# A change to a kernel

A Trainium2 kernel in Tile. Each change is traced through the code before it is run; then its result is given, and at the end why.

## The inputs

From the reference program:

~~~python
kernel_name = 'mk_conv_attn_hybrid_d2_conv_nchw256_2a61af'
~~~

The reference program's inputs, by name, type and shape:

~~~text
x: float32 [8, 256, 32, 32]
L0_conv_norm1_w: float32 [256]
L0_conv_norm1_b: float32 [256]
L0_conv_norm2_w: float32 [256]
L0_conv_norm2_b: float32 [256]
L0_conv_gamma1: float32 [256, 1, 1]
L0_conv_gamma2: float32 [256, 1, 1]
L0_conv_qkv_w: float32 [512, 256]
L0_conv_qkv_g: float32 [512]
L0_conv_qkv_b: float32 [512]
L0_conv_qkv_m: float32 [512]
L0_conv_qkv_v: float32 [512]
L0_conv_pe_w: float32 [256, 1, 3, 3]
L0_conv_pe_g: float32 [256]
L0_conv_pe_b: float32 [256]
L0_conv_pe_m: float32 [256]
L0_conv_pe_v: float32 [256]
L0_conv_proj_w: float32 [256, 256]
L0_conv_proj_g: float32 [256]
L0_conv_proj_b: float32 [256]
L0_conv_proj_m: float32 [256]
L0_conv_proj_v: float32 [256]
L0_conv_pi_w: float32 [1024, 256]
L0_conv_dw_w: float32 [1024, 1, 3, 3]
L0_conv_fft_p: float32 [256, 1, 1, 8, 5]
L0_conv_po_w: float32 [256, 512]
L1_attn_WQ: float32 [256, 256]
L1_attn_WK: float32 [256, 256]
L1_attn_WV: float32 [256, 256]
L1_ffn_Wr: float32 [256, 8]
L1_ffn_br: float32 [8]
L1_ffn_W1: float32 [8, 256, 256]
L1_ffn_b1: float32 [8, 256]
L1_ffn_g1: float32 [8, 256]
L1_ffn_be1: float32 [8, 256]
L1_ffn_m1: float32 [8, 256]
L1_ffn_v1: float32 [8, 256]
L1_ffn_W2: float32 [8, 256, 256]
L1_ffn_b2: float32 [8, 256]
L1_ffn_g2: float32 [8, 256]
L1_ffn_be2: float32 [8, 256]
L1_ffn_m2: float32 [8, 256]
L1_ffn_v2: float32 [8, 256]
L1_ffn_Wo: float32 [8, 256, 256]
L1_ffn_bo: float32 [8, 256]
~~~

## The kernel

This version passes the check below. Parts that the changes do not touch are left out, as marked.

~~~python
import math
from contextlib import ExitStack
import concourse.bass as bass
import concourse.tile as tile
from concourse import mybir
from concourse.masks import make_identity
from concourse._compat import with_exitstack
F32 = mybir.dt.float32
F32R = mybir.dt.float32r
BF16 = mybir.dt.bfloat16
AF = mybir.ActivationFunctionType
ALU = mybir.AluOpType
AX = mybir.AxisListType
PSUM = bass.MemoryType.PSUM
DRAM = bass.MemoryType.DRAM
P = 128
B, C, H, W = 8, 256, 32, 32
N = H * W
HALF = 512
KC = C // P
NH, KD, HD = 4, 32, 64
HID = 2 * C
NE = 8
PS = 8
NT = N // P
QC = 256
LIMIT = 1e25
BAND = PS * W
BN_EPS = 1e-5
RMS_EPS = 1e-6
LN_EPS = 1e-5
A_EPS = 1e-9
MOE_EPS = 1e-3
_VEC = [
    ("n1w", 2), ("n1b", 2), ("n2w", 2), ("n2b", 2), ("gam1", 2), ("gam2", 2),
    ("qkv_g", 4), ("qkv_b", 4), ("qkv_m", 4), ("qkv_v", 4),
    ("pe_g", 2), ("pe_b", 2), ("pe_m", 2), ("pe_v", 2),
    ("proj_g", 2), ("proj_b", 2), ("proj_m", 2), ("proj_v", 2),
    ("pe_w", 18), ("dw_w", 72),
    ("b1", 16), ("g1", 16), ("be1", 16), ("m1", 16), ("v1", 16),
    ("b2", 16), ("g2", 16), ("be2", 16), ("m2", 16), ("v2", 16),
    ("bo", 16),
]
_VOFF = {}
_n = 0
for _name, _w in _VEC:
    _VOFF[_name] = (_n, _w)
    _n += _w
NVEC = _n
class InOrder:
    def __init__(self, tc, engine):
        self._tc, self._engine = tc, engine
    def __getattr__(self, name):
        method = getattr(self._engine, name)
        def call(*args, **kwargs):
            return self._tc.keep_in_program_order(method(*args, **kwargs))
        return call
@with_exitstack
def conv_attn_hybrid_kernel(
    ctx: ExitStack,
    tc: tile.TileContext,
    x: bass.AP,
    vecs: bass.AP,
    qkv_wT: bass.AP,
    proj_wT: bass.AP,
    pi_wT: bass.AP,
    po_wT: bass.AP,
    fft_pT: bass.AP,
    wqT: bass.AP,
    wkT: bass.AP,
    wvT: bass.AP,
    wr: bass.AP,
    br: bass.AP,
    w1: bass.AP,
    w2: bass.AP,
    wo: bass.AP,
    c_dft: bass.AP,
    c_idft: bass.AP,
    c_sel: bass.AP,
    out: bass.AP,
):
    nc = tc.nc
    xv = x.rearrange("b (k p) h w -> b p k (h w)", p=P)
    ov = out.rearrange("b (k p) h w -> b p k (h w)", p=P)
    const = ctx.enter_context(tc.tile_pool(name="const", bufs=1))
    dram = ctx.enter_context(tc.tile_pool(name="dram", bufs=1, space=DRAM))
    small = ctx.enter_context(tc.tile_pool(name="small", bufs=4))
    vec = const.tile([P, NVEC], F32, name="vec")
    nc.sync.dma_start(vec, vecs)
    def col(name, i=0, n=1):
        o, w = _VOFF[name]
        assert i + n <= w
        return vec[:, o + i : o + i + n]
    def cols(name):
        return col(name, 0, _VOFF[name][1])
    ident = const.tile([P, P], F32, name="ident")
    make_identity(nc, ident)
    mean_c = const.tile([P, P], F32, name="mean_c")
    nc.gpsimd.memset(mean_c, 1.0 / C)
    def const_col(val, name):
        c = const.tile([P, 1], F32, tag=name, name=name)
        nc.gpsimd.memset(c, val)
        return c
    eps_bn = const_col(BN_EPS, "eps_bn")
    eps_rms = const_col(RMS_EPS, "eps_rms")
    eps_ln = const_col(LN_EPS, "eps_ln")
    eps_moe = const_col(MOE_EPS, "eps_moe")
    def bn_fold(g, b, m, v, eps, name, extra=None):
        n = _VOFF[g][1]
        s = const.tile([P, n], F32, tag=f"{name}_s", name=f"{name}_s")
        o = const.tile([P, n], F32, tag=f"{name}_o", name=f"{name}_o")
        nc.scalar.activation(s, cols(v), AF.Sqrt, bias=eps)
        nc.vector.reciprocal(s, s)
        nc.vector.tensor_mul(s, s, cols(g))
        if extra is None:
            nc.vector.tensor_mul(o, cols(m), s)
            nc.vector.tensor_sub(o, cols(b), o)
        else:
            nc.vector.tensor_sub(o, cols(extra), cols(m))
            nc.vector.tensor_mul(o, o, s)
            nc.vector.tensor_add(o, o, cols(b))
        return s, o
    def transpose_rows(p, width, pT, q0, ps_t):
        nj = width // P
        for j0 in range(0, nj, 4):
            jn = min(4, nj - j0)
            tp = ps_t.tile([P, 4, P], F32, tag="tp", name="tp")
            for j in range(jn):
                nc.tensor.transpose(tp[:, j, :], p[:, (j0 + j) * P : (j0 + j + 1) * P], ident)
            nc.scalar.copy(pT[:, j0 : j0 + jn, q0 : q0 + P], tp[:, :jn, :])
    t_d = [dram.tile([P, KC, N], F32, tag=f"td{b}", name=f"td{b}") for b in range(B)]
    def layer0_shifted():
        with ExitStack() as l0:
            wpool = l0.enter_context(tc.tile_pool(name="w0g", bufs=1))
            one = l0.enter_context(tc.tile_pool(name="one0g", bufs=1))
            two = l0.enter_context(tc.tile_pool(name="two0g", bufs=2))
            ps_s = l0.enter_context(tc.tile_pool(name="ps_s0g", bufs=2, space=PSUM))
            ps_t = l0.enter_context(tc.tile_pool(name="ps_t0g", bufs=2, space=PSUM))
            ps_m = l0.enter_context(tc.tile_pool(name="ps_m0g", bufs=2, space=PSUM))
            t = [None] * B
            def load_x(b):
                t[b] = two.tile([P, KC, N], F32, tag="t", name="t")
                nc.sync.dma_start(t[b], xv[b])
            load_x(0)
            qkvw = wpool.tile([P, KC, 2 * C], F32, name="qkvw")
            nc.sync.dma_start(qkvw, qkv_wT.rearrange("(k p) o -> p k o", p=P))
            projw = wpool.tile([P, KC, C], F32, name="projw")
            nc.sync.dma_start(projw, proj_wT.rearrange("(k p) o -> p k o", p=P))
            piw = wpool.tile([P, KC, 2 * HID], F32, name="piw")
            nc.sync.dma_start(piw, pi_wT.rearrange("(k p) o -> p k o", p=P))
            pow_ = wpool.tile([P, HID // P, C], F32, name="pow_")
            nc.sync.dma_start(pow_, po_wT.rearrange("(k p) o -> p k o", p=P))
            dft = wpool.tile([P, P], F32, name="dft")
            nc.sync.dma_start(dft, c_dft)
            idft = wpool.tile([P, P], F32, name="idft")
# ... lines 156 to 158 left out
            filt = wpool.tile([P, 2, C], F32, name="filt")
            with tc.tile_pool(name="fsetg", bufs=1) as fset:
                sel = fset.tile([nf, P], F32, name="sel")
                nc.sync.dma_start(sel, c_sel)
                fp = fset.tile([nf, C], F32, name="fp")
                nc.sync.dma_start(fp, fft_pT)
                fps = ps_m.tile([P, HALF], F32, tag="mm", name="fps")
# ... lines 166 to 175 left out
            def padded(name):
                p = one.tile([P, H + 2, W + 2], F32, tag=name, name=name)
                nc.gpsimd.memset(p, 0.0)
                return p
            vpad = [padded(f"vpad{i}") for i in range(KC)]
            hpad = [padded(f"hpad{i}") for i in range(2)]
            def interior(p, h):
                r = H // 2
                return p[:, 1 + h * r : 1 + (h + 1) * r, 1 : 1 + W]
            def dwconv(dst, p, wname, g):
                d3 = dst.rearrange("p (h w) -> p h w", w=W)
                for k in range(9):
                    src = p[:, k // 3 : k // 3 + H, k % 3 : k % 3 + W]
                    wk = col(wname, 9 * g + k)
                    if k == 0:
                        nc.vector.tensor_scalar_mul(d3, src, wk)
                    else:
                        nc.vector.scalar_tensor_tensor(d3, src, wk, d3, ALU.mult, ALU.add)
            def rms_norm(b, wname, bname):
                xn = one.tile([P, KC, N], F32, tag="xn", name="xn")
                for h in range(2):
                    hs = slice(h * HALF, (h + 1) * HALF)
                    sq = two.tile([P, KC, HALF], F32, tag="sq", name="sq", bufs=1)
                    for k in range(KC):
                        nc.gpsimd.tensor_mul(sq[:, k, :], t[b][:, k, hs], t[b][:, k, hs])
                    ms = ps_m.tile([P, HALF], F32, tag="mm", name="ms")
                    for k in range(KC):
                        nc.tensor.matmul(ms, mean_c, sq[:, k, :], start=(k == 0), stop=(k == KC - 1))
                    r = two.tile([P, HALF], F32, tag="r", name="r", bufs=1)
# ... lines 205 to 212 left out
            def conv1x1(ps, w, o0, src, hs):
                for k in range(KC):
                    nc.tensor.matmul(
                        ps, w[:, k, o0 : o0 + P], src[:, k, hs], start=(k == 0), stop=(k == KC - 1)
                    )
            def attention(b):
                xn = rms_norm(b, "n1w", "n1b")
                qk = one.tile([P, 2, N], F32, tag="qk", name="qk")
                o = one.tile([P, KC, N], F32, tag="o", name="o")
                for g in range(4):
                    for h in range(2):
                        hs = slice(h * HALF, (h + 1) * HALF)
                        pq = ps_m.tile([P, HALF], F32, tag="mm", name="pq")
                        conv1x1(pq, qkvw, g * P, xn, hs)
                        dst = qk[:, g, hs] if g < 2 else o[:, g - 2, hs]
                        nc.scalar.activation(
                            dst, pq, AF.Identity, bias=qkv_o[:, g : g + 1], scale=qkv_s[:, g : g + 1]
# ... lines 230 to 232 left out
                vT = one.tile([P, NT, C], F32, tag="vT", name="vT")
                for g in range(KC):
                    for j0 in range(0, NT, 4):
                        tp = ps_t.tile([P, 4, P], F32, tag="tp", name="tpv")
# ... lines 237 to 245 left out
                for hd in range(NH):
                    kp = slice(hd * KD, (hd + 1) * KD)
                    vp = slice((hd % 2) * HD, (hd % 2 + 1) * HD)
                    for qc in range(N // QC):
                        pT = two.tile([P, NT, QC], F32, tag="pT", name="pT")
                        for qt in range(QC // P):
                            q0 = qc * QC + qt * P
                            s = ps_s.tile([P, N], F32, tag="s", name="s")
# ... lines 254 to 258 left out
                            nm = small.tile([P, 1], F32, tag="nm", name="nm")
                            nc.vector.tensor_reduce(nm, s, AX.X, ALU.max, negate=True)
                            pr = two.tile([P, N], F32, tag="pr", name="pr")
                            sm = small.tile([P, 1], F32, tag="sm", name="sm")
                            nc.scalar.activation(pr, s, AF.Exp, bias=nm, accum_out=sm)
                            rs = small.tile([P, 1], F32, tag="rs", name="rs")
# ... lines 265 to 267 left out
                        po = ps_m.tile([P, HALF], F32, tag="mm", name="po")
# ... lines 269 to 279 left out
                for g in range(KC):
                    for h in range(2):
                        hs = slice(h * HALF, (h + 1) * HALF)
                        pp = ps_m.tile([P, HALF], F32, tag="mm", name="pp")
                        conv1x1(pp, projw, g * P, o, hs)
                        a = two.tile([P, HALF], F32, tag="ev", name="a")
# ... lines 286 to 289 left out
            def ffn(b):
                xn = rms_norm(b, "n2w", "n2b")
                yield
                ng = HID // P
                hid = []
                for g in range(ng):
                    halves = []
                    for side in range(2):
                        og = side * ng + g
                        pad = hpad[side]
                        for h in range(2):
                            hs = slice(h * HALF, (h + 1) * HALF)
                            ph = ps_m.tile([P, HALF], F32, tag="mm", name="ph")
                            conv1x1(ph, piw, og * P, xn, hs)
                            nc.scalar.copy(interior(pad, h), ph.rearrange("p (h w) -> p h w", w=W))
                        dst = two.tile([P, N], F32, tag="conv", name="conv", bufs=3)
# ... lines 306 to 308 left out
                    act = two.tile([P, N], F32, tag="hid", name="hid", bufs=ng)
                    blocks = act.rearrange("p (n k r c) -> p k n r c", r=PS, k=2, c=W // 2)
                    for k in range(2):
                        nc.scalar.activation(blocks[:, k], halves[0][:, k], AF.Gelu)
                        nc.gpsimd.tensor_mul(blocks[:, k], blocks[:, k], halves[1][:, k])
                    hid.append(act)
                for n in range(H // PS):
                    pz = ps_m.tile([P, 2, C], F32, tag="mm", name="pz")
                    for k in range(2):
                        for g in range(ng):
                            nc.tensor.matmul(
                                pz[:, k, :], hid[g][:, (2 * n + k) * P : (2 * n + k + 1) * P], pow_[:, g, :], start=(g == 0), stop=(g == ng - 1)
                            )
                    z = two.tile([P, 2, C], F32, tag="ev", name="zf")
                    nc.scalar.copy(z, pz)
                    pf = ps_m.tile([P, 2, C], F32, tag="mm", name="pf")
                    nc.tensor.matmul(pf, dft, z, start=True, stop=True)
                    gf = two.tile([P, 2, C], F32, tag="gf", name="gf")
                    nc.vector.tensor_mul(gf, pf, filt)
                    py = ps_m.tile([P, KC, PS, 2, W // 2], F32, tag="mm", name="py")
# ... lines 329 to 339 left out
            for _ in attention(0):
                pass
            for b in range(B):
                steps = ffn(b)
# ... lines 344 to 346 left out
                for _ in steps:
                    pass
                nc.sync.dma_start(t_d[b], t[b])
                if b + 2 < B:
                    load_x(b + 2)
    keep = ctx.enter_context(tc.tile_pool(name="keep", bufs=1))
    pe, act, dve, pool = (InOrder(tc, e) for e in (nc.tensor, nc.scalar, nc.vector, nc.gpsimd))
    t = [None] * B
    with ExitStack() as l0:
        wpool = l0.enter_context(tc.tile_pool(name="w0", bufs=1))
        one = l0.enter_context(tc.tile_pool(name="one0", bufs=1))
        two = l0.enter_context(tc.tile_pool(name="two0", bufs=2))
        ps_s = l0.enter_context(tc.tile_pool(name="ps_s0", bufs=2, space=PSUM))
        ps_o = l0.enter_context(tc.tile_pool(name="ps_o0", bufs=1, space=PSUM))
        ps_m = l0.enter_context(tc.tile_pool(name="ps_m0", bufs=2, space=PSUM))
        def load_x(b):
            t[b] = two.tile([P, KC, N], F32, tag="t", name="t", bufs=3)
            nc.sync.dma_start(t[b], xv[b])
        load_x(0)
        qkvw = wpool.tile([P, KC, 2 * C], F32, name="qkvw")
        nc.sync.dma_start(qkvw, qkv_wT.rearrange("(k p) o -> p k o", p=P))
        projw = wpool.tile([P, KC, C], F32, name="projw")
        nc.sync.dma_start(projw, proj_wT.rearrange("(k p) o -> p k o", p=P))
        piw = wpool.tile([P, KC, 2 * HID], F32, name="piw")
        nc.sync.dma_start(piw, pi_wT.rearrange("(k p) o -> p k o", p=P))
        pow_ = wpool.tile([P, HID // P, C], F32, name="pow_")
        nc.sync.dma_start(pow_, po_wT.rearrange("(k p) o -> p k o", p=P))
        dft = wpool.tile([P, P], F32, name="dft")
        nc.sync.dma_start(dft, c_dft)
        idft = wpool.tile([P, P], F32, name="idft")
# ... lines 377 to 379 left out
        filt = wpool.tile([P, 2, C], F32, name="filt")
        with tc.tile_pool(name="fset", bufs=1) as fset:
            sel = fset.tile([nf, P], F32, name="sel")
            nc.sync.dma_start(sel, c_sel)
            fp = fset.tile([nf, C], F32, name="fp")
            nc.sync.dma_start(fp, fft_pT)
            fps = ps_m.tile([P, HALF], F32, tag="mm", name="fps")
# ... lines 387 to 389 left out
        def through(w, bname, n, name):
            ps = ps_m.tile([P, HALF], F32, tag="mm", name="thr")
            for g in range(n):
                for k in range(KC):
                    nc.tensor.matmul(
                        ps[:, g : g + 1], w[:, k, g * P : (g + 1) * P], col(bname, k), start=(k == 0), stop=(k == KC - 1)
                    )
            r = const.tile([P, n], F32, tag=name, name=name)
            nc.vector.tensor_copy(r, ps[:, :n])
            return r
# ... lines 400 to 402 left out
        ones = const.tile([P, P], F32, name="ones")
        nc.gpsimd.memset(ones, 1.0)
        diag = one.tile([P, 4, P], F32, tag="full", name="diag")
        sps = ps_m.tile([P, 4, P], F32, tag="mm", name="sps")
# ... lines 407 to 414 left out
        pe_w = const.tile([P, KC, 9], F32, name="pe_w")
# ... lines 416 to 419 left out
        nc.vector.tensor_mul(proj_o, proj_o, cols("gam1"))
        ng = HID // P
        pi_o = through(piw, "n2b", 2 * ng, "pi_o")
        dw_w = cols("dw_w").rearrange("p (g k) -> p g k", k=9)
        dw_o = const.tile([P, 2 * ng], F32, name="dw_o")
        nc.vector.tensor_mul(dw_o, pi_o, dw_w[:, :, 4])
        pick_r = wpool.tile([P, NH // 2, P], F32R, name="pick_r")
        pickr = one.tile([P, NH, HD], F32, tag="full", name="pickr")
# ... lines 428 to 434 left out
        pick_n = wpool.tile([2 * nq, nq, P], F32R, name="pick_n")
        pickn = one.tile([2 * nq, nq, P], F32, tag="full", name="pickn")
# ... lines 437 to 443 left out
        mhalf = const.tile([P, nq], F32, name="mhalf")
        nc.gpsimd.memset(mhalf, -0.5)
        accs = keep.tile([P, 2, B, N // QC], F32, name="accs")
        def padded(name):
            p = one.tile([P, H + 2, W + 2], F32, tag=name, name=name)
            nc.gpsimd.memset(p, 0.0)
            return p
        vpad = [padded(f"vpad{i}") for i in range(KC)]
        hpad = [padded(f"hpad{i}") for i in range(2)]
        def interior(p, h):
            r = H // 2
            return p[:, 1 + h * r : 1 + (h + 1) * r, 1 : 1 + W]
        def rows(ap):
            return ap.rearrange("p (h w) -> p h w", w=W)
        def tap(dst, p, w, k):
            src = p[:, k // 3 : k // 3 + H, k % 3 : k % 3 + W]
            dve.scalar_tensor_tensor(rows(dst), src, w[:, k : k + 1], rows(dst), ALU.mult, ALU.add)
        OTHERS = (0, 1, 2, 3, 5, 6, 7, 8)
        def rms_norm(b, wname, xn):
            for h in range(2):
                sq = one.tile([P, KC, HALF], F32, tag="full", name="sq")
                act.activation(sq, t[b][:, :, h * HALF : (h + 1) * HALF], AF.Square)
                ms = ps_m.tile([P, nq], F32, tag="mm", name="ms")
# ... lines 467 to 471 left out
                y = small.tile([P, nq], F32, tag="y", name="y")
                act.activation(y, ms, AF.Identity, bias=eps_rms)
                r = small.tile([P, 2, nq], F32, tag="r", name="r")
                a = small.tile([P, nq], F32, tag="a", name="a")
                pool.tensor_tensor(a, y, mhalf, ALU.pow)
                pool.tensor_mul(y, y, a)
                pool.tensor_mul(y, y, a)
                pool.tensor_scalar(y, y, -0.5, 1.5, ALU.mult, ALU.add)
                pool.tensor_mul(a, a, y)
                pool.tensor_copy(r[:, 0, :].bitcast(F32R), a)
                pool.tensor_sub(r[:, 1, :].bitcast(F32R), a, r[:, 0, :])
                yield 2.0
                tr = ps_m.tile([2 * nq, P], F32, tag="mm", name="tr")
                pe.transpose(tr, r.rearrange("p a b -> p (a b)"), ident)
                rT = small.tile([2 * nq, P], F32R, tag="rT", name="rT", bufs=2)
                act.copy(rT, tr)
                yield 0.2
                rb = ps_m.tile([P, HALF], F32, tag="mm", name="rbn")
# ... lines 490 to 492 left out
                for k in range(KC):
                    dve.scalar_tensor_tensor(xn[:, k, hs], t[b][:, k, hs], col(wname, k), rb, ALU.mult, ALU.mult)
                yield 1.0
        def conv1x1(ps, w, o0, src, hs):
            for k in range(KC):
                pe.matmul(
                    ps, w[:, k, o0 : o0 + P], src[:, k, hs], start=(k == 0), stop=(k == KC - 1)
                )
# ... lines 501 to 503 left out
        def qkv_group(b, g, take):
            for h in range(2):
                hs = slice(h * HALF, (h + 1) * HALF)
                pq = ps_m.tile([P, HALF], F32, tag="mm", name="pq")
                conv1x1(pq, qkvw, g * P, att[b]["xn"], hs)
                take(hs, pq)
                yield 1.7
        def queries_keys(b):
            att[b] = {"xn": one.tile([P, KC, N], F32, tag="xn", name="xn")}
            yield from rms_norm(b, "n1w", att[b]["xn"])
            for g in range(2):
                hi = one.tile([P, N], F32R, tag=f"hi{g}", name="hi")
                lo = one.tile([P, N], F32, tag=f"lo{g}", name="lo")
                bias = qkv_o[:, g : g + 1]
                def take(hs, pq):
                    act.activation(hi[:, hs], pq, AF.Identity, bias=bias)
                    dve.scalar_tensor_tensor(lo[:, hs], pq, bias, hi[:, hs].bitcast(F32), ALU.add, ALU.subtract)
                yield from qkv_group(b, g, take)
                att[b][g] = (hi, lo)
        def stack(b):
            for g in range(2):
                hi, lo = att[b][g]
                name = ("qst", "kst")[g]
                att[b][name] = st = one.tile([P, NH, N], F32R, tag=name, name=name)
                for r in range(4):
                    src = (hi, lo, hi, lo)[r] if g == 0 else (hi, hi, lo, lo)[r]
                    for hd in range(NH):
                        nc.sync.dma_start(
                            st[r * KD : (r + 1) * KD, hd, :].bitcast(F32), src[hd * KD : (hd + 1) * KD, :].bitcast(F32)
                        )
        def values(b):
            vT = att[b]["vT"] = one.tile([P, NT, C], F32, tag="vT", name="vT")
            for g in range(KC):
                full = one.tile([P, N], F32, tag="full", name="vfull")
                def take(hs, pq):
                    act.activation(full[:, hs], pq, AF.Identity, bias=qkv_o[:, 2 + g : 3 + g])
                yield from qkv_group(b, 2 + g, take)
                pool.tensor_copy(vpad[g][:, 1 : 1 + H, 1 : 1 + W], rows(full))
                for j0 in range(0, NT, 4):
                    tp = ps_m.tile([P, 4, P], F32, tag="mm", name="tpv")
# ... lines 544 to 547 left out
        def v_conv(b):
            o = att[b]["o"] = one.tile([P, KC, N], F32, tag="o", name="o")
            for g in range(KC):
                mid = vpad[g][:, 1 : 1 + H, 1 : 1 + W]
                act.activation(rows(o[:, g, :]), mid, AF.Identity, bias=pe_o[:, g : g + 1], scale=pe_w[:, g, 4:5])
            for g in range(KC):
                for k in OTHERS:
                    tap(o[:, g, :], vpad[g], pe_w[:, g, :], k)
                    yield 1.3
        def attend(b):
            qst, kst, vT = (att[b][n] for n in ("qst", "kst", "vT"))
            nj = NT
            todo = []
            def product(po, sm, j, pT):
                for hd in range(NH):
                    pe.matmul(
                        po[hd % 2 * HD : (hd % 2 + 1) * HD, hd // 2, :],
                        vT[:, j, hd * HD : (hd + 1) * HD],
                        pT[:, hd, :],
                        start=(j == 0 and hd < 2),
                        stop=(j == nj - 1 and hd >= 2),
                    )
                for hd in range(NH):
                    pe.matmul(
                        sm[hd * KD : (hd + 1) * KD, :], ones[:, :KD], pT[:, hd, :], start=(j == 0), stop=(j == nj - 1)
                    )
            def close(c, po, sm):
                pu = two.tile([P, NH // 2, QC], F32, tag="ev", name="pu", bufs=3)
                act.copy(pu, po)
                ss = two.tile([P, QC], F32, tag="ss", name="ss", bufs=1)
                act.activation(ss, sm, AF.Copy, accum_out=accs[:, 0, b, c : c + 1])
                r = two.tile([P, QC], F32, tag="sr", name="sr", bufs=1)
                rh = two.tile([P, QC], F32R, tag="rh", name="rh", bufs=1)
                rl = two.tile([P, QC], F32R, tag="rl", name="rl", bufs=1)
                qs = slice(c * QC, (c + 1) * QC)
                def invert():
                    dve.reciprocal(r, ss)
                def split():
                    act.activation(rh, r, AF.Copy, accum_out=accs[:, 1, b, c : c + 1])
                    pool.tensor_sub(rl, r, rh.bitcast(F32))
                def spread():
                    rb = ps_m.tile([P, NH // 2, QC], F32, tag="mm", name="rb")
                    for pair in range(NH // 2):
                        pe.matmul(rb[:, pair, :], pick_r[:, pair, :], rh, start=True, stop=False)
                        pe.matmul(rb[:, pair, :], pick_r[:, pair, :], rl, start=False, stop=True)
                    o = att[b]["o"][:, :, qs]
                    dve.tensor_mul(pu, pu, rb)
                    dve.tensor_add(o, o, pu)
                return [None, invert, split, None, spread]
            def later():
                if todo:
                    step = todo.pop(0)
                    if step:
                        step()
            late = None
            for c in range(N // QC):
                qs = slice(c * QC, (c + 1) * QC)
                po = ps_o.tile([P, NH // 2, QC], F32, tag="po", name="po")
                sm = ps_o.tile([P, QC], F32, tag="sm", name="sums")
                for j in range(nj):
                    ks = slice(j * P, (j + 1) * P)
                    s = ps_s.tile([P, NH, QC], F32, tag="s", name="s")
                    for hd in range(NH):
                        pe.matmul(s[:, hd, :], kst[:, hd, ks], qst[:, hd, qs], start=True, stop=True)
                    pT = two.tile([P, NH, QC], F32, tag="pT", name="pT")
                    act.activation(pT, s, AF.Exp)
                    if late:
                        product(*late[:4])
                        if late[2] == nj - 1:
                            todo = close(c - 1, *late[:2])
                    late = (po, sm, j, pT)
                    later()
                    yield 1.75
            product(*late)
            todo = close(c, po, sm)
            att[b]["rest"] = todo
            yield 1.3
        def finish(b):
            for step in att[b]["rest"]:
                if step:
                    step()
                    yield 1.0
        def project(b):
            for h in range(2):
                hs = slice(h * HALF, (h + 1) * HALF)
                for g in range(KC):
                    pp = ps_m.tile([P, HALF], F32, tag="mm", name="pp")
                    conv1x1(pp, projw, g * P, att[b]["o"], hs)
                    a = two.tile([P, HALF], F32, tag="ev", name="a", bufs=3)
                    act.activation(
                        a, pp, AF.Identity, bias=proj_o[:, g : g + 1], scale=proj_s[:, g : g + 1]
                    )
                    pool.tensor_add(t[b][:, g, hs], t[b][:, g, hs], a)
                    yield 1.7
        def norm2(b):
            xn2[b] = one.tile([P, KC, N], F32, tag="xn2", name="xn2")
            yield from rms_norm(b, "n2w", xn2[b])
        def open_group(b, n):
            pad = hpad[n % 2]
            if n < ng:
                dst = two.tile([P, N], F32, tag="hid", name="x1", bufs=ng + 1)
            else:
                dst = two.tile([P, N], F32, tag="conv", name="conv", bufs=3)
            for h in range(2):
                hs = slice(h * HALF, (h + 1) * HALF)
                ph = ps_m.tile([P, HALF], F32, tag="mm", name="ph")
                conv1x1(ph, piw, n * P, xn2[b], hs)
                act.activation(interior(pad, h), rows(ph), AF.Identity, bias=pi_o[:, n : n + 1])
                act.activation(dst[:, hs], ph, AF.Identity, bias=dw_o[:, n : n + 1], scale=dw_w[:, n, 4:5])
            return pad, dst
        def hidden(b, lead):
            cur = None
            for i, us in enumerate(lead):
                if i == 11:
                    cur = open_group(b, 0)
                yield us
            if cur is None:
                cur = open_group(b, 0)
            hid = hid_of[b] = {"h": [], "out": [], "done": 0, "gelu": False}
            for n in range(2 * ng):
                pad, dst = cur
                for i, k in enumerate(OTHERS):
                    if i == 3 and n + 1 < 2 * ng:
                        if n + 2 == 2 * ng:
                            gelu(b)
                        cur = open_group(b, n + 1)
                    tap(dst, pad, dw_w[:, n, :], k)
                    yield 1.3
                hid["h"].append(dst)
                gate(b)
        def gate(b):
            hid = hid_of[b]
            if hid["gelu"]:
                while ng + hid["done"] < len(hid["h"]):
                    g = hid["done"]
                    prod = two.tile([P, N], F32, tag="hid", name="hid", bufs=ng + 1)
                    blocks = prod.rearrange("p (n k r c) -> p k n r c", r=PS, k=2, c=W // 2)
                    a, b2 = (hid["h"][j].rearrange("p (n r k c) -> p k n r c", r=PS, k=2, c=W // 2) for j in (g, ng + g))
                    for k in range(2):
                        pool.tensor_mul(blocks[:, k], a[:, k], b2[:, k])
                    hid["out"].append(prod)
                    hid["done"] += 1
        def gelu(b):
            hid = hid_of[b]
            if hid["gelu"]:
                return
            assert len(hid["h"]) >= ng
            for g in range(ng):
                act.activation(hid["h"][g], hid["h"][g], AF.Gelu)
            hid["gelu"] = True
            gate(b)
        def spectrum(b):
            hid = hid_of[b]["out"]
            nb = H // PS
            def first(n):
                pz = ps_s.tile([P, 2, C], F32, tag="s", name="pz")
                for k in range(2):
                    for g in range(ng):
                        blk = hid[g][:, (2 * n + k) * P : (2 * n + k + 1) * P]
                        pe.matmul(pz[:, k, :], blk, pow_[:, g, :], start=(g == 0), stop=(g == ng - 1))
                z = two.tile([P, 2, C], F32, tag="ev", name="zf", bufs=3)
                act.copy(z, pz)
                return z
            def second(z):
                pf = ps_m.tile([P, 2, C], F32, tag="mm", name="pf")
                pe.matmul(pf, dft, z, start=True, stop=True)
                gf = two.tile([P, 2, C], F32, tag="ev", name="gf", bufs=3)
                dve.tensor_mul(gf, pf, filt)
                return gf
            def third(n, gf):
                py = ps_o.tile([P, KC, PS, 2, W // 2], F32, tag="po", name="py")
                for g in range(KC):
                    for k in range(2):
                        pe.matmul(py[:, g, :, k, :], gf[:, k, g * P : (g + 1) * P], idft, start=True, stop=True)
                for g in range(KC):
                    tb = t[b][:, g, n * BAND : (n + 1) * BAND]
                    dve.scalar_tensor_tensor(
                        tb, py[:, g].rearrange("p r k c -> p (r k c)"), col("gam2", g), tb, ALU.mult, ALU.add
                    )
            z, gf = {}, {}
            for n in range(nb + 2):
                if n < nb:
                    z[n] = first(n)
                    yield 3.5
                if 1 <= n <= nb:
                    gf[n - 1] = second(z.pop(n - 1))
                    yield 0.9
                if n >= 2:
                    third(n - 2, gf.pop(n - 2))
                    yield 0.9
            nc.sync.dma_start(t_d[b], t[b])
            if b + 3 < B:
                load_x(b + 3)
        def together(main, side, ratio):
            a = s = 0.0
            for us in main:
                a += us
                while side is not None and s < ratio * a:
                    step = next(side, None)
                    if step is None:
                        side = None
                    else:
                        s += step
            for _ in side or ():
                pass
        def weave(main, side, every):
            for n, us in enumerate(main):
                yield us
                if n % every == every - 1:
                    step = next(side, None)
                    if step is not None:
                        yield step
            yield from side
        def none():
            yield from ()
        def between(i):
            if i >= 1:
                gelu(i - 1)
            if i + 1 < B:
                stack(i + 1)
                yield from weave(values(i + 1), finish(i), 1)
            else:
                yield from finish(i)
            yield from project(i)
            yield from weave(spectrum(i - 1) if i >= 1 else none(), norm2(i), 2)
        for _ in queries_keys(0):
            pass
        stack(0)
        for _ in values(0):
            pass
        load_x(2)
        for i in range(B):
            main = weave(attend(i), queries_keys(i + 1) if i + 1 < B else none(), 2)
            side = v_conv(i) if i == 0 else hidden(i - 1, v_conv(i))
            together(main, side, 0.5 if i == 0 else 1.2)
            for _ in between(i):
                pass
        for _ in hidden(B - 1, ()):
            pass
        gelu(B - 1)
        for _ in spectrum(B - 1):
            pass
        good = const.tile([P, 2 * B * N // QC], F32, name="good")
        nc.vector.tensor_scalar(good, accs.rearrange("p a b c -> p (a b c)"), LIMIT, None, ALU.is_le)
        nc.vector.tensor_reduce(good[:, 0:1], good, AX.X, ALU.min)
        votes = ps_m.tile([1, 1], F32, tag="mm", name="votes")
        nc.tensor.matmul(votes, good[:, 0:1], ones[:, 0:1], start=True, stop=True)
        bad = keep.tile([1, 1], mybir.dt.int32, name="bad")
        nc.vector.tensor_scalar(bad, votes, P - 0.5, None, ALU.is_lt)
    with tc.If(nc.values_load(bad[0:1, 0:1]) > 0):
        layer0_shifted()
    resid = ctx.enter_context(tc.tile_pool(name="resid", bufs=1))
    for b in range(B):
        t[b] = resid.tile([P, KC, N], F32, tag=f"t{b}", name=f"t{b}")
        nc.sync.dma_start(t[b], t_d[b])
    zpool = ctx.enter_context(tc.tile_pool(name="z", bufs=1))
    wm = ctx.enter_context(tc.tile_pool(name="wm", bufs=1))
    z = [zpool.tile([P, KC, N], F32, tag=f"z{b}", name=f"z{b}") for b in range(B)]
    wrs = wm.tile([P, KC, NE], F32, name="wrs")
    nc.sync.dma_start(wrs, wr.rearrange("(k p) e -> p k e", p=P))
    brs = wm.tile([1, NE], F32, name="brs")
    nc.sync.dma_start(brs, br)
    ones1 = wm.tile([1, P], F32, name="ones1")
    nc.gpsimd.memset(ones1, 1.0)
    wT = wm.tile([NE, N], F32, name="wT")
    def layer_norm(b, work, ps_m):
        for h in range(2):
            hs = slice(h * HALF, (h + 1) * HALF)
            mu = ps_m.tile([P, HALF], F32, tag="mm", name="mu")
            for k in range(KC):
                nc.tensor.matmul(mu, mean_c, t[b][:, k, hs], start=(k == 0), stop=(k == KC - 1))
            sq = work.tile([P, KC, HALF], F32, tag="sq", name="sq")
            for k in range(KC):
                nc.vector.tensor_sub(z[b][:, k, hs], t[b][:, k, hs], mu)
                nc.gpsimd.tensor_mul(sq[:, k, :], z[b][:, k, hs], z[b][:, k, hs])
            var = ps_m.tile([P, HALF], F32, tag="mm", name="var")
            for k in range(KC):
                nc.tensor.matmul(var, mean_c, sq[:, k, :], start=(k == 0), stop=(k == KC - 1))
            r = work.tile([P, HALF], F32, tag="r", name="r")
            nc.scalar.activation(r, var, AF.Sqrt, bias=eps_ln)
            nc.vector.reciprocal(r, r)
            for k in range(KC):
                nc.vector.tensor_mul(z[b][:, k, hs], z[b][:, k, hs], r)
    with ExitStack() as l1:
        wpool = l1.enter_context(tc.tile_pool(name="w1", bufs=1))
        one = l1.enter_context(tc.tile_pool(name="one1", bufs=1))
        two = l1.enter_context(tc.tile_pool(name="two1", bufs=2))
        ps_s = l1.enter_context(tc.tile_pool(name="ps_s1", bufs=2, space=PSUM))
        ps_t = l1.enter_context(tc.tile_pool(name="ps_t1", bufs=2, space=PSUM))
        ps_m = l1.enter_context(tc.tile_pool(name="ps_m1", bufs=2, space=PSUM))
        ws = []
        for nm_, src in (("wq", wqT), ("wk", wkT), ("wv", wvT)):
            w_ = wpool.tile([P, KC, C], F32, tag=nm_, name=nm_)
            nc.sync.dma_start(w_, src.rearrange("(k p) o -> p k o", p=P))
            ws.append(w_)
        wq_s, wk_s, wv_s = ws
        feat = wpool.tile([P, KC, N], F32, name="feat")
        def causal_attention(b):
            layer_norm(b, one, ps_m)
            q = one.tile([P, KC, N], F32, tag="q", name="q")
            kk = one.tile([P, KC, N], F32, tag="k", name="kk")
            for g in range(KC):
                for h in range(2):
                    hs = slice(h * HALF, (h + 1) * HALF)
                    for w_, dst, sc in ((wq_s, q, 1.0 / math.sqrt(C)), (wk_s, kk, 1.0)):
                        pq = ps_m.tile([P, HALF], F32, tag="mm", name="pq1")
                        for k in range(KC):
                            nc.tensor.matmul(
                                pq, w_[:, k, g * P : (g + 1) * P], z[b][:, k, hs], start=(k == 0), stop=(k == KC - 1)
                            )
                        nc.scalar.activation(dst[:, g, hs], pq, AF.Copy, scale=sc)
            v = one.tile([P, NT, C], F32, tag="v", name="v")
            for j in range(0, NT, 2):
                pv = ps_m.tile([P, 2, C], F32, tag="mm", name="pv")
                for i in range(2):
                    js = slice((j + i) * P, (j + i + 1) * P)
                    for k in range(KC):
                        nc.tensor.matmul(pv[:, i, :], z[b][:, k, js], wv_s[:, k, :], start=(k == 0), stop=(k == KC - 1))
                nc.vector.tensor_copy(v[:, j : j + 2, :], pv)
            for qc in range(N // QC):
                nq = QC // P
                pT = one.tile([P, NT, QC], F32, tag="pT", name="pT1")
                for qt in range(nq):
                    i = qc * nq + qt
                    q0 = i * P
                    width = q0 + P
                    s = ps_s.tile([P, N], F32, tag="s", name="s1")
                    for h in range(2):
                        hs = slice(h * HALF, (h + 1) * HALF)
                        for k in range(KC):
                            nc.tensor.matmul(
                                s[:, hs], q[:, k, q0 : q0 + P], kk[:, k, hs], start=(k == 0), stop=(k == KC - 1)
                            )
                    nm = small.tile([P, 1], F32, tag="nm", name="nm1")
                    nc.vector.tensor_reduce(nm, s, AX.X, ALU.max, negate=True)
                    pr = two.tile([P, N], F32, tag="pr", name="pr1")
                    nc.scalar.activation(pr[:, :width], s[:, :width], AF.Exp, bias=nm)
                    nc.gpsimd.affine_select(
                        out=pr[:, q0:width],
                        in_=pr[:, q0:width],
                        compare_op=ALU.is_ge,
                        fill=0.0,
                        base=0,
# ... lines 891 to 893 left out
                    sm = small.tile([P, 1], F32, tag="sm", name="sm1")
# ... lines 895 to 897 left out
                    rs = small.tile([P, 1], F32, tag="rs", name="rs1")
# ... lines 899 to 902 left out
                po = ps_m.tile([P, KC, QC], F32, tag="mm", name="po1")
# ... lines 904 to 912 left out
        for b in range(B):
            causal_attention(b)
            layer_norm(b, one, ps_m)
            if b == 0:
                nc.gpsimd.tensor_copy(feat, z[b])
            else:
                nc.gpsimd.tensor_add(feat, feat, z[b])
        nc.vector.tensor_scalar_mul(feat, feat, 1.0 / B)
        pwT = ps_s.tile([NE, N], F32, tag="s", name="pwT")
        for i in range(NT):
            lg = ps_m.tile([P, NE], F32, tag="mm", name="lg")
# ... lines 924 to 926 left out
            nm = small.tile([P, 1], F32, tag="nm", name="nmg")
            nc.vector.tensor_reduce(nm, lg, AX.X, ALU.max, negate=True)
            ge = small.tile([P, NE], F32, tag="ge", name="ge")
            sm = small.tile([P, 1], F32, tag="sm", name="smg")
            nc.scalar.activation(ge, lg, AF.Exp, bias=nm, accum_out=sm)
            rs = small.tile([P, 1], F32, tag="rs", name="rsg")
# ... lines 933 to 936 left out
    with ExitStack() as l2:
        wp = l2.enter_context(tc.tile_pool(name="we", bufs=2))
        hp = l2.enter_context(tc.tile_pool(name="hp", bufs=2))
        ps = l2.enter_context(tc.tile_pool(name="ps2", bufs=8, space=PSUM))
        s1, o1 = bn_fold("g1", "be1", "m1", "v1", eps_moe, "bn1", extra="b1")
        s2, o2 = bn_fold("g2", "be2", "m2", "v2", eps_moe, "bn2", extra="b2")
        sel8 = hp.tile([NE, NE, P], F32, name="sel8", bufs=1)
        nc.gpsimd.memset(sel8, 0.0)
# ... lines 945 to 953 left out
        for e in range(NE):
            w1s = wp.tile([P, KC, C], F32, tag="w1s", name="w1s")
            nc.sync.dma_start(w1s, w1[e].rearrange("(k p) o -> p k o", p=P))
            w2s = wp.tile([P, KC, C], F32, tag="w2s", name="w2s")
            nc.sync.dma_start(w2s, w2[e].rearrange("(k p) o -> p k o", p=P))
            wos = wp.tile([P, KC, C], F32, tag="wos", name="wos")
            nc.sync.dma_start(wos, wo[e].rearrange("(k p) o -> p k o", p=P))
            wb = wp.tile([P, N], F32, tag="wb", name="wb")
            for h in range(2):
                hs = slice(h * HALF, (h + 1) * HALF)
                pw = ps.tile([P, HALF], F32, tag="mm", name="pw")
                nc.tensor.matmul(pw, sel8[:, e, :], wT[:, hs], start=True, stop=True)
                nc.scalar.copy(wb[:, hs], pw)
            for b in range(B):
                for h in range(2):
                    hs = slice(h * HALF, (h + 1) * HALF)
                    def layer(dst, w_, src, sc, bi):
                        for g in range(KC):
                            pm = ps.tile([P, HALF], F32, tag="mm", name="pm")
                            for k in range(KC):
                                nc.tensor.matmul(
                                    pm, w_[:, k, g * P : (g + 1) * P], src[:, k, :], start=(k == 0), stop=(k == KC - 1)
                                )
                            c = KC * e + g
                            nc.scalar.activation(
                                dst[:, g, :], pm, AF.Relu, bias=bi[:, c : c + 1], scale=sc[:, c : c + 1]
                            )
                    h1 = hp.tile([P, KC, HALF], F32, tag="h1", name="h1")
                    layer(h1, w1s, z[b][:, :, hs], s1, o1)
                    h2 = hp.tile([P, KC, HALF], F32, tag="h2", name="h2")
                    layer(h2, w2s, h1, s2, o2)
                    for g in range(KC):
                        py = ps.tile([P, HALF], F32, tag="mm", name="pye")
# ... lines 987 to 990 left out
                        y = hp.tile([P, HALF], F32, tag="y", name="y", bufs=3)
# ... lines 992 to 997 left out
_ARRAYS = [
# ... lines 999 to 1001 left out
def _dft_constants(np):
# ... lines 1003 to 1005 left out
    for v in range(nv):
        for u in range(ps):
            edge = v in (0, ps // 2)
            if edge and u > ps // 2:
                continue
            alone = edge and u in (0, ps // 2)
            row = np.zeros((ps, nv))
            row[u, v] += 0.5 if edge else 1.0
            if edge:
                row[(-u) % ps, v] += 0.5
            phase = 2.0 * np.pi * (u * yy + v * xx) / ps
            norm = np.sqrt((1.0 if alone else 2.0) / (ps * ps))
            basis.append(norm * np.cos(phase))
            sel.append(row)
# ... lines 1020 to 1030 left out
def kernel(**inputs):
    import numpy as _np
    import concourse.bacc as _bacc
    import concourse.tile as _tile
    from concourse import mybir as _mybir
    from concourse.bass_utils import run_bass_kernel_spmd as _run
    i = {k: _np.asarray(v) for k, v in inputs.items()}
    l0, l1 = "L0_conv_", "L1_ffn_"
# ... lines 1039 to 1042 left out
    def groups(a):
        return a.reshape(-1, P).T
    def taps(a):
        return a.reshape(-1, P, 9).transpose(1, 0, 2).reshape(P, -1)
# ... lines 1047 to 1082 left out
    for name in _ARRAYS:
        a = _np.ascontiguousarray(given[name])
        arrays[f"in_{name}_dram"] = a
        args.append(nc.dram_tensor(f"in_{name}_dram", a.shape, _mybir.dt.from_np(a.dtype), kind="ExternalInput").ap())
    args.append(nc.dram_tensor("out_0_dram", (B, C, H, W), F32, kind="ExternalOutput").ap())
    with _tile.TileContext(nc) as tc:
        conv_attn_hybrid_kernel(tc, *args)
    r = _run(nc, [arrays], core_ids=[0])
    return r.results[0]["out_0_dram"]
~~~

## The check

Each version is built for the chip and then run in the instruction-level simulator with its race detector on. The run must end, and the outputs must be finite and agree with the reference within bounds. A version can fail by a data race, a semaphore race, a deadlock, NaN or inf, wrong values, a read of memory that it has not written, or a refusal by the build. The simulator fills memory that was never written with NaN and refuses most reads of bytes that still belong to an earlier tile. Tile gives a tile its slot at its first write; tiles of one tag take their slots in the order in which the code first writes them, while other ready work may be reordered; a deadlock over slots is found when the kernel is built. The race detector takes semaphore waits and drains, with what follows from them, as order. Queue order serves between TensorE's matmuls and transposes, except in the row-tile case below; on another engine it does not order a compute instruction's write after an earlier compute instruction's read, whatever the distance. It also counts as data races, when nothing orders them, two engines on one PSUM bank and 32-partition quadrant, reads included; two matmuls from different row tiles of one tiling mode into one bank and quadrant; and two Pool instructions in which different Q7 cores both read or both write the same 16 partitions, the cores being counted from each operand's start partition. A wait on an engine's compute instruction covers its earlier compute instructions. Most reads of SBUF or PSUM bytes last written under another tensor's name are refused, padding included.

## Change 1, to the kernel above

~~~diff
--- before.py
+++ after.py
@@ -25,6 +25,7 @@
 NT = N // P
 QC = 256
 LIMIT = 1e25
+SIDE = 0.89
 BAND = PS * W
 BN_EPS = 1e-5
 RMS_EPS = 1e-6
@@ -658,7 +659,7 @@
         def hidden(b, lead):
             cur = None
             for i, us in enumerate(lead):
-                if i == 11:
+                if i == 15:
                     cur = open_group(b, 0)
                 yield us
             if cur is None:
@@ -667,7 +668,7 @@
             for n in range(2 * ng):
                 pad, dst = cur
                 for i, k in enumerate(OTHERS):
-                    if i == 3 and n + 1 < 2 * ng:
+                    if i == 4 and n + 1 < 2 * ng:
                         if n + 2 == 2 * ng:
                             gelu(b)
                         cur = open_group(b, n + 1)
@@ -684,7 +685,7 @@
                     blocks = prod.rearrange("p (n k r c) -> p k n r c", r=PS, k=2, c=W // 2)
                     a, b2 = (hid["h"][j].rearrange("p (n r k c) -> p k n r c", r=PS, k=2, c=W // 2) for j in (g, ng + g))
                     for k in range(2):
-                        pool.tensor_mul(blocks[:, k], a[:, k], b2[:, k])
+                        dve.tensor_mul(blocks[:, k], a[:, k], b2[:, k])
                     hid["out"].append(prod)
                     hid["done"] += 1
         def gelu(b):
@@ -760,7 +761,10 @@
             yield from side
         def none():
             yield from ()
-        def between(i):
+        def main_of(i):
+            if i >= 1:
+                yield from weave(norm2(i - 1), spectrum(i - 2) if i >= 2 else none(), 1)
+            yield from weave(attend(i), queries_keys(i + 1) if i + 1 < B else none(), 2)
             if i >= 1:
                 gelu(i - 1)
             if i + 1 < B:
@@ -769,7 +773,6 @@
             else:
                 yield from finish(i)
             yield from project(i)
-            yield from weave(spectrum(i - 1) if i >= 1 else none(), norm2(i), 2)
         for _ in queries_keys(0):
             pass
         stack(0)
@@ -777,11 +780,12 @@
             pass
         load_x(2)
         for i in range(B):
-            main = weave(attend(i), queries_keys(i + 1) if i + 1 < B else none(), 2)
-            side = v_conv(i) if i == 0 else hidden(i - 1, v_conv(i))
-            together(main, side, 0.5 if i == 0 else 1.2)
-            for _ in between(i):
-                pass
+            if i == 0:
+                together(main_of(i), v_conv(i), 0.5)
+            else:
+                together(main_of(i), hidden(i - 1, v_conv(i)), SIDE)
+        for _ in weave(norm2(B - 1), spectrum(B - 2), 1):
+            pass
         for _ in hidden(B - 1, ()):
             pass
         gelu(B - 1)
~~~

### Trace

1. The hunks, in order.
 - `SIDE = 0.89` is a Python number used only by `together`.
 - `hidden`: the first `open_group` moves from lead index 11 to 15. It touches tags `hid` and `mm`, `hpad[0]` and `xn2[b]`.
 - `hidden`: the next group opens at tap 4 instead of 3 (`hid`/`conv`, the other `hpad`).
 - `gate`: the product moves from Pool to Vector (tag `hid`, read of `conv`).
 - `between(i)` becomes `main_of(i)`: norm2(i-1) woven with spectrum(i-2), then attend(i) with queries_keys(i+1), then gelu, stack, values, finish, project.
 - The old trailing spectrum/norm2 weave goes.
 - The driver runs `together(main_of(i), ...)`, and after the loop weaves norm2(7) with spectrum(6).

2. Coverage. norm2(0..6) run in main_of(1..7) and norm2(7) after the loop. spectrum(0..5) run in main_of(2..7), spectrum(6) in the final weave, and spectrum(7) last. Each batch gets each stage once, so nothing is lost or doubled.

3. Is xn2[i-1] written before `open_group(i-1, 0)` reads it? `v_conv` yields 16 times at 1.3, indices 0 to 15, so `i == 15` is reached, with s = 15 × 1.3 = 19.5. `while ... s < ratio * a` needs a > 19.5 / 0.89 = 21.91. norm2 yields 2.0, 0.2, 1.0 twice, 6.4 in all.
 - At i = 1 there is no spectrum, so norm2 is complete at a = 6.4.
 - At i ≥ 2 the weave alternates: 2.0, 3.5, 0.2, 3.5, 1.0, 0.9, 2.0, 3.5, 0.2, 0.9, 1.0, so the last xn2 write is traced by a = 18.7.
 Both come before 21.91, so the read follows its writer.

4. Tag `hid` has `bufs=ng + 1`, five slots. At the start of together(i), i ≥ 2, four hold the products of batch i-2 and one is free. Could x1 tiles of batch i-1 ask for a slot before spectrum(i-2) has read the products, with the engines held in program order? After a = 18.7 comes third(0)'s preceding stage, `second`/`third` at 0.9, giving 19.6; then `first(3)` is traced and a = 23.1. The spectrum yields are 3.5 | 3.5, 0.9 | 3.5, 0.9, 0.9 | 3.5, ..., so six of them precede first(3). At a = 19.6 the side limit is 17.44, so index 15 is not reached. At a = 23.1 the limit is 20.56, and open_group(0) follows first(3). `first(3)` is the last reader of `hid[g]`. x1_0 takes the free slot, x1_1..x1_3 take three released ones, and product 0 takes the fourth. Every release lies earlier in the trace.

5. Later `hid` requests: product 1 takes x1_0's slot, whose last reader is product 0's two multiplies, earlier on Vector. Is that a same-engine write after read with nothing ordering it? The slot handover is a tile release that depends on all accessors, and Tile places the semaphores for it; the operation is under a tile, not raw. The fact that both instructions are on Vector therefore needs no queue order.

6. Tag `conv`, three slots: dst4, dst5 and dst6 fill it, and dst7 needs dst4 released. In `hidden`, `if n + 2 == 2 * ng: gelu(b)` runs before `open_group(b, 7)` at n = 6, and by then len(h) = 6, so `gate` forms products 0 and 1 and releases dst4 and dst5. Moving to tap 4 leaves this order alone. hpad[(n+1)%2] was last read by group n-1, whose taps are all traced already.

7. Does `gelu(i-1)` in main_of meet `assert len(hid["h"]) >= ng`, or a missing `hid_of[i-1]`? ng = 512/128 = 4. attend yields 32 × 1.75 + 1.3 = 57.3. queries_keys yields 6.4 + 4 × 1.7 = 13.2. spectrum yields 14 + 3.6 + 3.6 = 21.2.
 - i = 1: a = 6.4 + 57.3 + 13.2 = 76.9; the side limit is 68.4.
 - i = 2..6: a = 98.1; the limit is 87.3.
 - i = 7: a = 84.9; the limit is 75.6.
 The fourth append happens on the resume at s = 20.8 + 4 × 10.4 = 62.4. All three limits exceed it, i = 1 by 6.0. The assertion holds.

8. Gate's arithmetic. At i = 1, len(h) = 4 makes `4 + 0 < 4` false, and the later appends call `gate` again. At i = 2, s near 87.3 gives len(h) = 6 and two products. hidden is drained by the end of together, so `out` has four products before spectrum(i-2) uses them in the next trip.

9. The multiply on Vector: fp32 SBUF inputs from partition 0, output SBUF. `blocks[:, k]` is [128, 4, 8, 16] and `a[:, k]` the same shape with row step 32, three free dims. The Trainium skill's VectorE page warns only when two SBUF inputs start in different quadrants; both start at 0. Two whole-tile inputs at the 1× rate are ordinary. The operand is legal.

10. Tag `t`, three slots. load_x(i+1) now comes at the end of spectrum(i-2), in main_of(i). Its reader is queries_keys(i+1), in the next `yield from`. The first weave ends with `yield from side`, which completes spectrum.
 - i = 1 reads t[2], loaded up front.
 - i = 2: spectrum(0) stores t[0] and loads 3; queries_keys(3) follows.
 - i = 6: spectrum(4) loads 7.
 - i = 7: 5 + 3 = 8 stops.
 The replaced tile t[i-2] has been stored, and the DMA waits by Tile's release.

11. Does the main stream overrun the side on `o` or `vpad`? v_conv ends at s = 20.8, i.e. a near 23.4 (near 41.6 at i = 0). At i = 0 attend alone gives 57.3, and values(1), which overwrites vpad, and project(0) come after. The first `spread` adds into `att[b]["o"]` well after v_conv's first step has created and filled it; later taps are additions too. The single `o` slot was last read by project(i-1), before together(i).

12. xn2 has one slot: norm2(i-1) writes it at the head of main_of(i), after together(i-1) drained hidden(i-2), whose open_group(7) is its last reader. Tag `full`: sq of norm2 never interleaves with vfull of values, since they are sequential inside main_of; the side uses neither.

13. Tag `ev`, three slots: z, gf, pu and a all belong to main. In the spectrum z0, z1, gf0 fill it; z2 takes z0 after pf(0), gf1 takes z1 after pf(1), z3 takes gf0 after third(0). These releases precede each request. PSUM `s` and `po` see spectrum wholly before attend. `mm` tiles, from norm, groups and spectrum, are evacuated before the yield in the printed lines; rms_norm's left-out lines are unchanged. No request waits on something issued later.

14. End of loop: the final weave completes norm2(7) and spectrum(6) before `hidden(B - 1, ())`, which opens with `cur is None` and reads xn2[7]. Its gelu comes at n = 6, and the later `gelu(B - 1)` returns at once. spectrum(7) then has four products.

15. Weighing. The riskiest new access is the x1 tiles of batch i-1 claiming `hid` slots while spectrum(i-2) is in flight. It is closed by `if i == 15`: first(3) is traced at a = 23.1, in the main step just before the open. The gelu assertion has a margin of 68.4 against 62.4. Values are the same sums in a changed interleaving. The forecast is that the version passes.

Verdict before the run: it passes the check (chance of passing: 89 in 100).

### Result

The version passed the check. It also gave the right result on a Trainium2 chip.

## Why change 1 passed

A near version read memory that it had not written, or went out of bounds:

~~~text
RuntimeError: Attempt to read data for sbuf tensor xn2_2216 (id: 247) accessed memory that's potentially conflicting with
  - xn2_1182 (line 644, id: 144)
~~~

From that version to this one:

~~~diff
--- before.py
+++ after.py
@@ -26,5 +26,5 @@
 QC = 256
 LIMIT = 1e25
-SIDE = 0.9
+SIDE = 0.89
 BAND = PS * W
 BN_EPS = 1e-5
@@ -660,5 +660,5 @@
             cur = None
             for i, us in enumerate(lead):
-                if i == 11:
+                if i == 15:
                     cur = open_group(b, 0)
                 yield us
@@ -669,5 +669,5 @@
                 pad, dst = cur
                 for i, k in enumerate(OTHERS):
-                    if i == 3 and n + 1 < 2 * ng:
+                    if i == 4 and n + 1 < 2 * ng:
                         if n + 2 == 2 * ng:
                             gelu(b)
@@ -742,11 +742,4 @@
         def together(main, side, ratio):
             a = s = 0.0
-            import sys as _sys
-            def tick(g, n):
-                tot=0
-                for u in g:
-                    tot+=u; yield u
-                print(n,tot,file=_sys.stderr)
-            main=tick(main,'main'); side=tick(side,'side')
             for us in main:
                 a += us
@@ -771,5 +764,5 @@
         def main_of(i):
             if i >= 1:
-                yield from weave(spectrum(i - 2) if i >= 2 else none(), norm2(i - 1), 2)
+                yield from weave(norm2(i - 1), spectrum(i - 2) if i >= 2 else none(), 1)
             yield from weave(attend(i), queries_keys(i + 1) if i + 1 < B else none(), 2)
             if i >= 1:
@@ -792,5 +785,5 @@
             else:
                 together(main_of(i), hidden(i - 1, v_conv(i)), SIDE)
-        for _ in weave(spectrum(B - 2), norm2(B - 1), 2):
+        for _ in weave(norm2(B - 1), spectrum(B - 2), 1):
             pass
         for _ in hidden(B - 1, ()):
~~~

The easiest break was `open_group(b, 0)` reading both halves of `xn2[b]` before `norm2` had written the second. The near run shows it.

There, for i of 2 or more, the main yields are 3.5, 3.5, 2.0, 0.9, 3.5, 0.2, 0.9, 0.9, 1.0, so a = 16.4 with only half h = 0 of `xn2` written. Index 11 is resumed once 14.3 < 0.9 × a, and 0.9 × 16.4 = 14.76. `conv1x1(ph, piw, n * P, xn2[b], hs)` then reads h = 1, bytes still owned by the previous `xn2` tile in the one slot, which matches the message; that the two tiles are batches 1 and 0 is likely.

In this version `weave(norm2(i - 1), ..., 1)` gives the last write by a = 18.7, and `if i == 15` needs a > 19.5 / 0.89 = 21.91, met at 23.1. By the same count (not run), either edit alone fails: index 11 with the new weave opens at 16.6, and index 15 with the old weave opens at 22.8, before its second-half write. The ratio 0.89 alone changes nothing: 14.3 / 0.89 = 16.07 is below 16.4.

The rule comes from the message: most reads of bytes that another tile owns are refused, this one included. Tile orders accesses in traced order, so a reader written before its writer gets no wait for it.

The trace in hindsight. The forecast was right. Step 3 decided it and recounts correctly: 18.7 against 21.91. It rests partly on left-out lines of `rms_norm`, which could hold a yield; the pass settles that doubt.

Step 6, "so `gate` forms products 0 and 1", holds at that point only for batch 7. For batches 0 to 6 the main stream's `gelu` comes first, since the limits 68.4, 87.3 and 75.6 lie below s = 88.4, where `hidden` makes its call.

Step 15, "The riskiest new access is the x1 tiles", picks the wrong place: by step 4's own count x1_0 takes the free fifth slot, so that open need not wait for `first(3)`. The risk the near run shows is the `xn2` read, closed in step 3. Step 4 also mislabels the 0.9 that brings a to 19.6: it is `third(0)` itself, not the stage before it; its count stands. The `hid`, `ev` and assertion doubts are settled by the pass.

To carry over. When a change moves a producer generator into a stream paced against its consumer by summed yields, add up both streams to the producer's last write and the consumer's first read, for trips with and without the woven partner.
